# A change to a kernel

A Trainium2 kernel in Tile for eight cores. Each change is traced through the code before it is run; then its result is given, and at the end why.

## The inputs

From the reference program:

~~~python
kernel_name = 'mk_early_fusion_d1_tok_img512_r4_732556'
~~~

The reference program's inputs, by name, type and shape, before any split over the cores:

~~~text
x: bfloat16 [16, 2, 104, 104]
txt: bfloat16 [16, 512, 128]
L0_tok_gamma: bfloat16 [10, 104, 104]
L0_tok_beta: bfloat16 [10, 104, 104]
L0_tok_W: bfloat16 [128, 10, 8, 8]
L0_tok_b: bfloat16 [128]
L0_attn_log_decay: bfloat16 [128]
L0_attn_mix_w: bfloat16 [128, 128]
L0_attn_mix_b: bfloat16 [128]
L0_ffn_Wg: bfloat16 [128, 8]
L0_ffn_Wgu: bfloat16 [8, 128, 512]
L0_ffn_bgu: bfloat16 [8, 512]
L0_ffn_Wd: bfloat16 [8, 256, 128]
L0_ffn_bd: bfloat16 [8, 128]
~~~

## The kernel

This version passes the check below.

~~~python
from concourse import bass, mybir
F32 = mybir.dt.float32
BF16 = mybir.dt.bfloat16
ACTF = mybir.ActivationFunctionType
ALU = mybir.AluOpType
AX = mybir.AxisListType
NE = 8
GROUPS = [list(range(8))]
def input_shard_spec():
    ax = ("core_a", "core_b", "hbm")
    return {"x": (ax, None, None, None), "txt": (ax, None, None)}
def kernel(tc, ins, outs):
    nc = tc.nc
    x, txt = ins["x"], ins["txt"]
    gamma, beta = ins["L0_tok_gamma"], ins["L0_tok_beta"]
    W, tok_b = ins["L0_tok_W"], ins["L0_tok_b"]
    ld, mixw, mixb = ins["L0_attn_log_decay"], ins["L0_attn_mix_w"], ins["L0_attn_mix_b"]
    Wg, Wgu, bgu = ins["L0_ffn_Wg"], ins["L0_ffn_Wgu"], ins["L0_ffn_bgu"]
    Wd, bd = ins["L0_ffn_Wd"], ins["L0_ffn_bd"]
    out = outs[0]
    with (
        tc.sbuf_pool(name="const", bufs=1) as cp,
        tc.sbuf_pool(name="work", bufs=2) as wp,
        tc.psum_pool(name="ps", bufs=2) as pp,
        tc.tile_pool(name="dram", bufs=1, space=bass.MemoryType.DRAM) as dp,
    ):
        XS = cp.tile([104, 3, 4, 112], BF16, name="XS")
        GB = cp.tile([104, 2, 10, 104], BF16, name="GB")
        Wn = cp.tile([128, 10, 8, 8], BF16, name="Wn")
        TX = cp.tile([128, 2, 4, 128], BF16, name="TX")
        ldb = cp.tile([128, 128], BF16, name="ldb")
        cols = cp.tile([128, 3], BF16, name="cols")
        mwn = cp.tile([128, 128], BF16, name="mwn")
        wg_n = cp.tile([128, NE], BF16, name="wg_n")
        wgr = cp.tile([128, NE, 512], BF16, name="wgr")
        wgu = cp.tile([128, NE, 512], BF16, name="wgu")
        wd = cp.tile([128, NE, 2, 128], BF16, name="wd")
        bdp = cp.tile([128, 128], BF16, name="bdp")
        bgp = cp.tile([128, 512], BF16, name="bgp")
        ones_b = cp.tile([128, 512], BF16, name="ones_b")
        nc.vector.memset(ones_b[:], 1.0)
        nc.vector.memset(XS[96:104, 1], 0.0)
        nc.vector.memset(XS[0:4, 2], 0.0)
        nc.gpsimd.memset(XS[:, :, :, 0:4], 0.0)
        nc.gpsimd.memset(XS[:, :, :, 108:112], 0.0)
        xh_ = x[:].rearrange("b c h w -> h (b c) w")
        nc.scalar.dma_start(out=GB[:, 0], in_=gamma[:].rearrange("c h w -> h c w"))
        nc.sync.dma_start(out=XS[:, 0, :, 4:108], in_=xh_)
        nc.sync.dma_start(out=XS[0:100, 1, :, 4:108], in_=xh_[4:104])
        nc.scalar.dma_start(out=XS[4:104, 2, :, 4:108], in_=xh_[0:100])
        nc.sync.dma_start(out=Wn[:].rearrange("e c h w -> e (c h w)"), in_=W[:].rearrange("e c h w -> e (c h w)"))
        nc.scalar.dma_start(out=ldb[:], in_=ld[:].partition_broadcast(128))
        nc.sync.dma_start(out=TX[:], in_=txt[:].rearrange("b (p j) c -> p b j c", j=4))
        nc.sync.dma_start(out=cols[:, 0:1], in_=ld[:].rearrange("(p o) -> p o", o=1))
        nc.sync.dma_start(out=GB[:, 1], in_=beta[:].rearrange("c h w -> h c w"))
        nc.sync.dma_start(out=cols[:, 1:2], in_=tok_b[:].rearrange("(p o) -> p o", o=1))
        nc.sync.dma_start(out=cols[:, 2:3], in_=mixb[:].rearrange("(p o) -> p o", o=1))
        nc.sync.dma_start(out=mwn[:], in_=mixw[:, :])
        nc.sync.dma_start(out=wg_n[:], in_=Wg[:, :])
        nc.gpsimd.memset(bgp[:], 0.0)
        nc.gpsimd.memset(bdp[:], 0.0)
        nc.sync.dma_start(out=bgp[0:NE], in_=bgu[:, :])
        nc.sync.dma_start(out=wgr[:], in_=Wgu[:].rearrange("e d h -> d e h"))
        nc.sync.dma_start(out=wd[:], in_=Wd[:].rearrange("e (c h) d -> h e c d", c=2))
        nc.sync.dma_start(out=bdp[0:NE], in_=bd[:, :])
        warm = pp.tile([128, 512], F32, tag="acc", bufs=1, name="warm")
        for k in range(9):
            nc.tensor.matmul(warm[:], lhsT=ones_b[:, 0:128], rhs=ones_b[:], start=True, stop=True)
        idf = cp.tile([128, 128], F32, name="idf")
        idb = cp.tile([128, 128], BF16, name="idb")
        nc.gpsimd.affine_select(out=idb[:], in_=ones_b[:, 0:128], pattern=[[-1, 128]], compare_op=ALU.is_equal,
                                fill=0.0, base=0, channel_multiplier=1)
        mh = cp.tile([128, 4], F32, name="mh")
        nc.gpsimd.memset(mh[:], -0.5)
        Aw = cp.tile([104, 2, 128], BF16, name="Aw")
        nc.gpsimd.memset(Aw[:, 1], -2.0)
        nc.gpsimd.affine_select(out=Aw[:, 1], in_=Aw[:, 1], pattern=[[0, 128]], compare_op=ALU.is_ge, fill=-1.0,
                                base=-4, channel_multiplier=1)
        nc.gpsimd.affine_select(out=Aw[:, 1], in_=Aw[:, 1], pattern=[[0, 128]], compare_op=ALU.is_ge, fill=-1.0,
                                base=99, channel_multiplier=-1)
        nc.vector.tensor_scalar(out=Aw[:, 0], in0=Aw[:, 1], scalar1=-2.0, scalar2=1.0, op0=ALU.mult, op1=ALU.add)
        nt = cp.tile([128, 6], F32, name="nt")
        nc.gpsimd.iota(nt[:, 0:4], pattern=[[-1, 4]], base=-169, channel_multiplier=-4,
                       allow_small_or_imprecise_dtypes=True)
        nc.gpsimd.iota(nt[:, 4:6], pattern=[[-128, 2]], base=0, channel_multiplier=-1,
                       allow_small_or_imprecise_dtypes=True)
        it = cp.tile([128, 512 + 169], F32, name="it")
        nc.gpsimd.iota(it[:, 0:512], pattern=[[1, 4], [4, 128]], base=-511, channel_multiplier=0,
                       allow_small_or_imprecise_dtypes=True)
        nc.gpsimd.iota(it[:, 512:681], pattern=[[1, 169]], base=-680, channel_multiplier=0,
                       allow_small_or_imprecise_dtypes=True)
        spb = cp.tile([128, 128], F32, name="spb")
        spc = cp.tile([128, 1], F32, name="spc")
        ps = cp.tile([128, 6, 128], BF16, name="ps")
        pt = cp.tile([128, 681], F32, name="pt")
        nc.vector.tensor_scalar(out=spb[:], in0=ldb[:], scalar1=-30.0, scalar2=None, op0=ALU.max)
        nc.vector.tensor_scalar(out=spc[:], in0=cols[:, 0:1], scalar1=-30.0, scalar2=None, op0=ALU.max)
        for sp in (spb, spc):
            nc.scalar.activation(out=sp[:], in_=sp[:], func=ACTF.Exp, scale=-1.0)
        for sp in (spb, spc):
            nc.scalar.activation(out=sp[:], in_=sp[:], func=ACTF.Ln, bias=1.0)
        for i in (4, 5, 0, 1, 2, 3):
            nc.scalar.activation(out=ps[:, i], in_=spb[:], func=ACTF.Exp, scale=nt[:, i:i + 1])
        nc.scalar.activation(out=pt[:], in_=it[:], func=ACTF.Exp, scale=spc[:])
        Wp = cp.tile([128, 8, 10, 8], BF16, name="Wp")
        nc.gpsimd.tensor_copy(out=Wp[:], in_=Wn[:].rearrange("e c h w -> e h c w"))
        WT = cp.tile([80, 8, 128], BF16, name="WT")
        for q in range(2):
            pw = pp.tile([128, 4, 128], BF16, tag="m", name="pw")
            for k in range(4):
                nc.tensor.transpose(out=pw[0:80, k], in_=Wp[:, q * 4 + k].rearrange("e c w -> e (c w)"),
                                    identity=idb[:])
            nc.scalar.activation(out=WT[:, q * 4:q * 4 + 4], in_=pw[0:80], func=ACTF.Copy)
        XG = cp.tile([104, 4, 13, 10, 8], BF16, name="XG")
        XT = cp.tile([80, 4, 13, 104], BF16, name="XT")
        def to_patches(k):
            for lo, hi in ((0, 7), (7, 13)):
                pxt = pp.tile([128, 7, 104], BF16, tag="u", bufs=3, name="pxt")
                for t in range(lo, hi):
                    nc.tensor.transpose(out=pxt[0:80, t - lo], in_=XG[:, k, t].rearrange("p c w -> p (c w)"),
                                        identity=idb[0:104, 0:104])
                if lo == 0:
                    nc.scalar.activation(out=XT[:, k, lo:hi], in_=pxt[0:80, 0:hi - lo], func=ACTF.Copy)
                else:
                    nc.vector.tensor_copy(out=XT[:, k, lo:hi], in_=pxt[0:80, 0:hi - lo])
        SH = [(0, 4), (1, 0), (1, 8), (2, 0), (2, 8)]
        for b in range(2):
            for s_, (rb, o) in enumerate(SH):
                nc.vector.tensor_tensor(
                    out=XG[:, b, :, 2 * s_:2 * s_ + 2].rearrange("p t c w -> p c t w"),
                    in0=XS[:, rb, 2 * b:2 * b + 2, o:o + 104].rearrange("p c (t w) -> p c t w", w=8),
                    in1=GB[:, 0, 2 * s_:2 * s_ + 2].rearrange("p c (t w) -> p c t w", w=8), op=ALU.mult)
            to_patches(b)
        for k in range(2):
            nc.gpsimd.tensor_copy(out=XG[:, 2 + k].rearrange("p t c w -> p c t w"),
                                  in_=GB[:, k].rearrange("p c (t w) -> p c t w", w=8))
            to_patches(2 + k)
        SQ = cp.tile([104, 4, 104], BF16, name="SQ")
        X0 = XS[:, 0, :, 4:108]
        nc.scalar.activation(out=SQ[:], in_=X0, func=ACTF.Square)
        st = cp.tile([128, 2, 2], F32, name="st")
        for k, src in enumerate((X0, SQ[:])):
            pst = pp.tile([128, 4, 104], F32, tag="m", name="pst")
            nc.tensor.matmul(pst[:], lhsT=Aw[:, 0], rhs=src, start=True, stop=False, skip_group_check=True)
            nc.tensor.matmul(pst[:, :, 0:4], lhsT=Aw[:, 1], rhs=src[:, :, 0:4], start=False, stop=False,
                             skip_group_check=True)
            nc.tensor.matmul(pst[:, :, 100:104], lhsT=Aw[:, 1], rhs=src[:, :, 100:104], start=False, stop=True,
                             skip_group_check=True)
            nc.vector.tensor_reduce(out=st[:, k], in_=pst[:].rearrange("p (b c) w -> p b (c w)", b=2), axis=AX.X,
                                    op=ALU.add)
        NPIX = 10.0 * 104 * 104
        sm = cp.tile([128, 8], F32, name="sm")
        nc.vector.tensor_scalar(out=sm[:, 0:2], in0=st[:, 0], scalar1=1.0 / NPIX, scalar2=None, op0=ALU.mult)
        nc.vector.tensor_tensor(out=sm[:, 6:8], in0=sm[:, 0:2], in1=sm[:, 0:2], op=ALU.mult)
        nc.vector.tensor_scalar(out=sm[:, 2:4], in0=st[:, 1], scalar1=1.0 / NPIX, scalar2=1e-7, op0=ALU.mult,
                                op1=ALU.add)
        nc.vector.tensor_tensor(out=sm[:, 2:4], in0=sm[:, 2:4], in1=sm[:, 6:8], op=ALU.subtract)
        nc.gpsimd.tensor_tensor(out=sm[:, 4:6], in0=sm[:, 2:4], in1=mh[:, 0:2], op=ALU.pow)
        nc.vector.scalar_tensor_tensor(out=sm[:, 6:8], in0=sm[:, 0:2], scalar=-1.0, in1=sm[:, 4:6], op0=ALU.mult,
                                       op1=ALU.mult)
        def conv(dst, k, n):
            for q in range(8):
                nc.tensor.matmul(dst.rearrange("p b (y t) -> p b y t", t=13), lhsT=WT[:, q],
                                 rhs=XT[:, k:k + n].rearrange("p b t (y h) -> p b y t h", h=8)[:, :, :, :, q],
                                 start=q == 0, stop=q == 7)
        colf = cp.tile([128, 3], F32, name="colf")
        nc.vector.tensor_copy(out=colf[:], in_=cols[:])
        pgb = pp.tile([128, 2, 169], F32, tag="g", name="pgb")
        conv(pgb[:], 2, 2)
        cG = cp.tile([128, 169], F32, name="cG")
        cB = cp.tile([128, 169], F32, name="cB")
        nc.scalar.activation(out=cG[:], in_=pgb[:, 0], func=ACTF.Copy)
        nc.scalar.activation(out=cB[:], in_=pgb[:, 1], func=ACTF.Identity, bias=colf[:, 1:2])
        hT = cp.tile([128, 2, 256], F32, name="hT")
        nc.gpsimd.memset(hT[:, :, 169:256], 0.0)
        nc.vector.tensor_copy(out=idf[:], in_=idb[:])
        cc_ = cp.tile([128, 2, 169], F32, name="cc_")
        def ln_stats(src, n, key):
            bs = wp.tile([128, 4, 6], F32, tag="bs", name="bs" + key)
            mv = wp.tile([128, 4, 2], F32, tag="mv", bufs=3, name="mv" + key)
            ve = wp.tile([128, 4], F32, tag="ve", name="ve" + key)
            rs = wp.tile([128, 4], F32, tag="rs", bufs=3, name="rs" + key)
            for i in range(n):
                nc.vector.bn_stats(out=bs[:, i], in_=src[:, i])
            for i in range(n):
                nc.vector.bn_aggr(out=mv[:, i], in_=bs[:, i])
            nc.vector.tensor_scalar(out=ve[:, 0:n], in0=mv[:, 0:n, 1], scalar1=1e-5, scalar2=None, op0=ALU.add)
            for i in range(0, n, 2):
                nc.gpsimd.tensor_tensor(out=rs[:, i:i + 2], in0=ve[:, i:i + 2], in1=mh[:, i:i + 2], op=ALU.pow)
            return mv, rs
        def ln_u(src, n, psb, key):
            mv, rs = ln_stats(src, n, key)
            xh = wp.tile([128, 4, 128], F32, tag="xh", name="xh" + key)
            u = cp.tile([128, n, 128], BF16, name="u" + key)
            for i in range(n):
                nc.vector.scalar_tensor_tensor(out=xh[:, i], in0=src[:, i], scalar=mv[:, i, 0:1], in1=ps[:, psb + i],
                                               op0=ALU.subtract, op1=ALU.mult)
            for i in range(n):
                nc.vector.tensor_scalar(out=u[:, i], in0=xh[:, i], scalar1=rs[:, i:i + 1], scalar2=None,
                                        op0=ALU.mult)
            return u
        uI = []
        carry = cp.tile([128, 2], F32, name="carry")
        def image(b):
            pxc = pp.tile([128, 1, 169], F32, tag="g", name="pxc")
            conv(pxc[:], b, 1)
            nc.vector.scalar_tensor_tensor(out=cc_[:, b], in0=cG[:], scalar=sm[:, 6 + b:7 + b], in1=cB[:],
                                           op0=ALU.mult, op1=ALU.add)
            nc.vector.scalar_tensor_tensor(out=hT[:, b, 0:169], in0=pxc[:, 0], scalar=sm[:, 4 + b:5 + b],
                                           in1=cc_[:, b], op0=ALU.mult, op1=ALU.add)
            ph = pp.tile([128, 2, 128], F32, tag="m", name="ph")
            for i in range(2):
                nc.tensor.transpose(out=ph[:, i], in_=hT[:, b, i * 128:(i + 1) * 128], identity=idf[:])
            u = ln_u(ph, 2, 4, f"I{b}")
            pca = pp.tile([128, 1], F32, tag="u", bufs=3, name="pca")
            for i in range(2):
                nc.tensor.matmul(pca[:], lhsT=u[:, i], rhs=ones_b[:, 0:1], start=i == 0, stop=i == 1)
            nc.vector.tensor_copy(out=carry[:, b:b + 1], in_=pca[:])
            uI.append(u)
        image(0)
        mwT = cp.tile([128, 128], BF16, name="mwT")
        MBC = cp.tile([128, 128], BF16, name="MBC")
        nc.vector.tensor_copy(out=MBC[:], in_=cols[:, 2:3].to_broadcast([128, 128]))
        pw = pp.tile([128, 128], BF16, tag="m", name="pw")
        nc.tensor.transpose(out=pw[:], in_=mwn[:], identity=idb[:])
        nc.vector.tensor_copy(out=mwT[:], in_=pw[:])
        pM = pp.tile([128, 2, NE], F32, tag="m", name="pM")
        nc.tensor.matmul(pM[:, 0], lhsT=mwn[:], rhs=wg_n[:], start=True, stop=True)
        nc.tensor.matmul(pM[:, 1], lhsT=ones_b[:, 0:128], rhs=wg_n[:], start=True, stop=True)
        Mh = cp.tile([128, NE], BF16, name="Mh")
        Ml = cp.tile([128, NE], BF16, name="Ml")
        sWg = cp.tile([128, NE], F32, name="sWg")
        wgf = cp.tile([128, NE], F32, name="wgf")
        nc.vector.tensor_copy(out=Mh[:], in_=pM[:, 0])
        nc.vector.tensor_tensor(out=Ml[:], in0=pM[:, 0], in1=Mh[:], op=ALU.subtract)
        nc.vector.tensor_copy(out=sWg[:], in_=pM[:, 1])
        nc.vector.tensor_copy(out=wgf[:], in_=wg_n[:])
        trit = cp.tile([128, 4, 4, 128], BF16, name="trit")
        for j in range(4):
            nc.gpsimd.affine_select(out=trit[:, j].rearrange("p a b -> p (a b)"), in_=ones_b[:],
                                    pattern=[[1, 4], [4, 128]], compare_op=ALU.is_ge, fill=0.0, base=-j,
                                    channel_multiplier=-4)
        TT = cp.tile([128, 2, 512], BF16, name="TT")
        def text(b):
            u = ln_u(TX[:, b], 4, 0, f"T{b}")
            ptt = pp.tile([128, 512], BF16, tag="u", bufs=3, name="ptt")
            for j in range(4):
                nc.tensor.transpose(out=ptt[:, j * 128:(j + 1) * 128], in_=TX[:, b, j], identity=idb[:])
            nc.scalar.activation(out=TT[:, b], in_=ptt[:], func=ACTF.Copy)
            return u
        tri = cp.tile([128, 2, 169], BF16, name="tri")
        for i in range(2):
            nc.gpsimd.affine_select(out=tri[:, i], in_=ones_b[:, 0:169], pattern=[[1, 169]], compare_op=ALU.is_ge,
                                    fill=0.0, base=-128 * i, channel_multiplier=-1)
        sel = cp.tile([128, NE, 128], BF16, name="sel")
        nc.gpsimd.memset(sel[:], 1.0)
        nc.gpsimd.affine_select(out=sel[:], in_=sel[:], pattern=[[-1, NE], [0, 128]], compare_op=ALU.is_equal,
                                fill=0.0, base=0, channel_multiplier=1)
        se0 = cp.tile([128, NE, 128], BF16, name="se0")
        nc.gpsimd.memset(se0[:], 0.0)
        nc.gpsimd.tensor_copy(out=se0[:, :, 0:1], in_=sel[:, :, 0:1])
        fold = cp.tile([128, 128], BF16, name="fold")
        nc.gpsimd.tensor_copy(out=fold[:], in_=idb[:])
        nc.gpsimd.memset(fold[0:1, :], -1.0)
        nc.gpsimd.memset(fold[:, 0:1], 0.0)
        TIL = [(128 * j, 128) for j in range(4)]
        TII = [(0, 128), (128, 41), (169, 128), (297, 41)]
        def bc4(t, n=NE):
            return t.rearrange("p (o c) -> p o c", o=1).to_broadcast([128, 4, n])
        def attn(key, tiles, N, y, hterm, urgent):
            ve_ = nc.vector if urgent else nc.gpsimd
            pm = pp.tile([128, 4, 128], F32, tag="m", name="pm" + key)
            pl = pp.tile([128, 4, NE], F32, tag="m", name="pl" + key)
            x2 = cp.tile([128, 4, 128], BF16, name="x2" + key)
            nc.gpsimd.memset(x2[:, :, 0:1], 1.0)
            cb = cp.tile([128, 4, 128], BF16, name="cb" + key)
            nc.gpsimd.memset(cb[:], 0.0)
            for dst, rb, rf, ry in ((pm, idb[:], idf[:], [mwT]), (pl, wg_n[:], wgf[:], [Mh, Ml])):
                for i in range(4):
                    lh, r = hterm(i, rb, rf)
                    nc.tensor.matmul(dst[:, i], lhsT=lh, rhs=r, start=i == 0, stop=False, skip_group_check=True)
                    nc.tensor.matmul(dst[:, i], lhsT=MBC[:], rhs=rb, start=False, stop=False, skip_group_check=True)
                for i in range(4):
                    for r in ry:
                        nc.tensor.matmul(dst[:, i], lhsT=y(i), rhs=r[:], start=False, stop=i == 3 and r is ry[-1],
                                         skip_group_check=True)
            mv, rs = ln_stats(pm, 4, "2" + key)
            h2 = cp.tile([128, 4, 128], F32, name="h2" + key)
            nc.scalar.activation(out=h2[:], in_=pm[:], func=ACTF.Copy)
            for i in range(4):
                src = pm if urgent else h2
                ve_.tensor_scalar(out=x2[:, i, 1:128], in0=src[:, i, 1:128], scalar1=mv[:, i, 0:1],
                                  scalar2=rs[:, i:i + 1], op0=ALU.subtract, op1=ALU.mult)
            lg = wp.tile([128, 4, NE], F32, tag="lg", name="lg" + key)
            mx = wp.tile([128, 4, 8], F32, tag="mx", name="mx" + key)
            hs = wp.tile([128, 4, 1], F32, tag="hs", name="hs" + key)
            dl = wp.tile([128, 4, NE], F32, tag="dl", name="dl" + key)
            mk = wp.tile([128, 4, NE], F32, tag="mk", name="mk" + key)
            ve_.tensor_tensor(out=mk[:], in0=mv[:, :, 0:1].to_broadcast([128, 4, NE]), in1=bc4(sWg[:]), op=ALU.mult)
            nc.vector.tensor_tensor(out=lg[:], in0=pl[:], in1=mk[:], op=ALU.subtract)
            for i in range(4):
                nc.vector.max(out=mx[:, i], in_=lg[:, i])
            ve_.tensor_tensor(out=hs[:], in0=mx[:, :, 0:1], in1=mx[:, :, 1:2], op=ALU.add)
            ve_.tensor_scalar(out=hs[:], in0=hs[:], scalar1=0.5, scalar2=None, op0=ALU.mult)
            ve_.tensor_tensor(out=dl[:], in0=lg[:], in1=hs[:].to_broadcast([128, 4, NE]), op=ALU.subtract)
            ve_.tensor_tensor(out=dl[:], in0=dl[:],
                              in1=rs[:].rearrange("p (a o) -> p a o", o=1).to_broadcast([128, 4, NE]), op=ALU.mult)
            nc.scalar.activation(out=dl[:], in_=dl[:], func=ACTF.Tanh)
            nc.vector.tensor_tensor(out=mk[:], in0=lg[:], in1=mx[:, :, 1:2].to_broadcast([128, 4, NE]), op=ALU.is_ge)
            ve_.tensor_scalar(out=dl[:], in0=dl[:], scalar1=0.5, scalar2=0.5, op0=ALU.mult, op1=ALU.add)
            ve_.tensor_tensor(out=cb[:, :, 0:NE], in0=dl[:], in1=mk[:], op=ALU.mult)
            def tok(t):
                return t[:] if N == 512 else t[:, 0:340].rearrange("p (b t) -> p b t", b=2)[:, :, 0:169]
            def sb(t):
                return t[:] if N == 512 else t[:].rearrange("p (b t) -> p b t", b=2)
            px = pp.tile([128, 512], BF16, tag="m", name="px" + key)
            for i, (o, m) in enumerate(tiles):
                o += N != 512 and i > 1
                nc.tensor.transpose(out=px[:, o:o + m], in_=x2[0:m, i], identity=idb[0:m, 0:m])
            xb = cp.tile([128, N], BF16, name="xb" + key)
            nc.scalar.activation(out=sb(xb), in_=tok(px), func=ACTF.Copy)
            pcT = pp.tile([128, 512], BF16, tag="m", name="pcT" + key)
            for i, (o, m) in enumerate(tiles):
                o += N != 512 and i > 1
                nc.tensor.transpose(out=pcT[:, o:o + m], in_=cb[0:m, i], identity=idb[0:m, 0:m])
            cT = cp.tile([128, N], BF16, name="cT" + key)
            nc.vector.tensor_copy(out=sb(cT), in_=tok(pcT))
            bc = cp.tile([128, NE, N], BF16, name="bc" + key)
            cD = dp.tile([NE, N], BF16, name="cD" + key)
            nc.sync.dma_start(out=cD[:], in_=cT[0:NE, :])
            for e in range(0, NE, 2):
                nc.sync.dma_start(out=bc[:, e:e + 2], in_=cD[e:e + 2, :].partition_broadcast(128))
            return h2, xb, cT, bc
        def attn_text(b, u, urgent):
            pc = pp.tile([128, 512], F32, tag="m", name=f"pcT{b}")
            for j in range(4):
                nc.tensor.matmul(pc[:], lhsT=u[:, j], rhs=trit[:, j].rearrange("p a b -> p (a b)"), start=j == 0,
                                 stop=j == 3)
            y = cp.tile([128, 512], BF16, name=f"yT{b}")
            nc.vector.scalar_tensor_tensor(out=y[:], in0=pc[:], scalar=carry[:, b:b + 1], in1=pt[:, 0:512],
                                           op0=ALU.add, op1=ALU.mult)
            return attn(f"T{b}", TIL, 512, lambda i: y[:, i * 128:(i + 1) * 128],
                        lambda i, rb, rf: (TT[:, b, i * 128:(i + 1) * 128], rb), urgent)
        def attn_image():
            pc = pp.tile([128, 2, 256], F32, tag="m", name="pcI")
            for b in range(2):
                for i in range(2):
                    nc.tensor.matmul(pc[:, b, 0:169], lhsT=uI[b][:, i], rhs=tri[:, i], start=b == 0 and i == 0,
                                     stop=b == 1 and i == 1, skip_group_check=True)
            y = cp.tile([128, 2, 256], BF16, name="yI")
            nc.gpsimd.memset(y[:, :, 169:256], 0.0)
            for b in range(2):
                nc.vector.tensor_tensor(out=y[:, b, 0:169], in0=pc[:, b, 0:169], in1=pt[:, 512:681], op=ALU.mult)
            return attn("I", TII, 338, lambda i: y[:, i // 2, i % 2 * 128:i % 2 * 128 + 128],
                        lambda i, rb, rf: (hT[:, i // 2, i % 2 * 128:i % 2 * 128 + 128], rf), False)
        u0 = text(0)
        g0 = attn_text(0, u0, True)
        for e in range(NE):
            pf = pp.tile([128, 512], F32, tag="u", bufs=3, name="pf")
            nc.tensor.matmul(pf[:], lhsT=fold[:], rhs=wgr[:, e], start=True, stop=False)
            nc.tensor.matmul(pf[:], lhsT=se0[:, e], rhs=bgp[:], start=False, stop=True)
            nc.scalar.activation(out=wgu[:, e], in_=pf[:], func=ACTF.Copy)
        u1 = text(1)
        image(1)
        g1 = attn_text(1, u1, False)
        gI = attn_image()
        def ffn(key, tiles, N, h2, xb, cT, bc, osb, nsel):
            acc = pp.tile([128, 4, 128], F32, tag="acc", bufs=1, name="acc" + key)
            for i, (o, m) in enumerate(tiles):
                nc.tensor.matmul(acc[0:m, i], lhsT=cT[:, o:o + m], rhs=bdp[:], start=i == 0, stop=False,
                                 skip_group_check=True)
            pend = []
            def down(last=False):
                e, c, h = pend.pop(0)
                for i, (o, m) in enumerate(tiles):
                    nc.tensor.matmul(acc[0:m, i], lhsT=h[:, o:o + m], rhs=wd[:, e, c], start=False,
                                     stop=last and i == len(tiles) - 1, skip_group_check=True)
            def make_xc(e):
                xc = wp.tile([128, 512], BF16, tag="xc", bufs=3, name="xc" + key)
                if e < nsel:
                    pb = pp.tile([128, 512], F32, tag="m", name="pb" + key)
                    nc.tensor.matmul(pb[:, 0:N], lhsT=sel[:, e], rhs=cT[:], start=True, stop=True)
                    nc.vector.tensor_tensor(out=xc[:, 0:N], in0=pb[:, 0:N], in1=xb[:], op=ALU.mult)
                else:
                    nc.gpsimd.tensor_tensor(out=xc[:, 0:N], in0=bc[:, e], in1=xb[:], op=ALU.mult)
                return xc
            nxt = make_xc(0)
            for e in range(NE):
                xc = nxt
                for c in range(2):
                    g = pp.tile([128, 512], F32, tag="g", name="g" + key)
                    u = pp.tile([128, 512], F32, tag="u", bufs=3, name="u" + key)
                    nc.tensor.matmul(g[:, 0:N], lhsT=wgu[:, e, c * 128:c * 128 + 128], rhs=xb[:], start=True,
                                     stop=True)
                    nc.tensor.matmul(u[:, 0:N], lhsT=wgu[:, e, 256 + c * 128:384 + c * 128], rhs=xc[:, 0:N],
                                     start=True, stop=True)
                    s = wp.tile([128, 512], BF16, tag="s", bufs=3, name="s" + key)
                    nc.scalar.activation(out=s[:, 0:N], in_=g[:, 0:N], func=ACTF.Silu)
                    h = wp.tile([128, 512], BF16, tag="h", bufs=4, name="h" + key)
                    nc.vector.tensor_tensor(out=h[:, 0:N], in0=u[:, 0:N], in1=s[:, 0:N], op=ALU.mult)
                    pend.append((e, c, h))
                    if c == 0 and e + 1 < NE:
                        nxt = make_xc(e + 1)
                    if len(pend) > 2:
                        down()
            down()
            down(last=True)
            if tiles is TIL:
                nc.vector.tensor_tensor(out=osb[:], in0=acc[:], in1=h2[:], op=ALU.add)
            else:
                for k, m in ((0, 128), (1, 41)):
                    nc.vector.tensor_tensor(
                        out=osb[0:m].rearrange("p (b k) c -> p b k c", k=2)[:, :, k],
                        in0=acc[0:m].rearrange("p (b k) c -> p b k c", k=2)[:, :, k],
                        in1=h2[0:m].rearrange("p (b k) c -> p b k c", k=2)[:, :, k], op=ALU.add)
        oI = cp.tile([128, 4, 128], BF16, name="oI")
        oT = [cp.tile([128, 4, 128], BF16, name=f"oT{b}") for b in range(2)]
        nc.gpsimd.memset(oI[:], 0.0)
        aI = cp.tile([128, 8, 512], BF16, name="aI")
        aT = [cp.tile([128, 8, 512], BF16, name=f"aT{b}") for b in range(2)]
        def gather(dst, src):
            with tc.collective(replica_groups=GROUPS, shared_outs=[dst[:]], sems=1) as cc:
                (recv,) = cc.sems
                cc.remote_dma_broadcast_einops(dst[:], src, remote_sem=recv, repeat="R p f -> S p R f")
                cc.wait_inc(recv, 16, acquire=[dst[:]])
        def store_text(b):
            gather(aT[b], oT[b][:].rearrange("p i c -> p (i c)"))
            nc.sync.dma_start(
                out=out[:].rearrange("(r b) t c -> b r t c", b=2)[b, :, 169:681].rearrange("r (p j) c -> p r (j c)", j=4),
                in_=aT[b][:])
        ov = out[:].rearrange("(r b) t c -> b t r c", b=2)
        ffn("T0", TIL, 512, *g0, oT[0], 3)
        store_text(0)
        ffn("T1", TIL, 512, *g1, oT[1], 0)
        store_text(1)
        ffn("I", TII, 338, *gI, oI, 0)
        gather(aI, oI[:].rearrange("p i c -> p (i c)"))
        for b in range(2):
            for k, (t0, m) in enumerate(((0, 128), (128, 41))):
                i = 2 * b + k
                nc.sync.dma_start(out=ov[b, t0:t0 + m], in_=aI[0:m, :, i * 128:(i + 1) * 128])
~~~

## The check

Each version is built for the chip and then run in the instruction-level simulator with its race detector on. The run must end, and the outputs must be finite and agree with the reference within bounds. A version can fail by a data race, a semaphore race, a deadlock, NaN or inf, wrong values, a read of memory that it has not written, or a refusal by the build. The simulator fills memory that was never written with NaN and refuses most reads of bytes that still belong to an earlier tile. Tile gives a tile its slot at its first write; tiles of one tag take their slots in the order in which the code first writes them, while other ready work may be reordered; a deadlock over slots is found when the kernel is built.

## Change 1, to the kernel above

~~~diff
--- before.py
+++ after.py
@@ -37,32 +37,35 @@
         wd = cp.tile([128, NE, 2, 128], BF16, name="wd")
         bdp = cp.tile([128, 128], BF16, name="bdp")
         bgp = cp.tile([128, 512], BF16, name="bgp")
-        ones_b = cp.tile([128, 512], BF16, name="ones_b")
-        nc.vector.memset(ones_b[:], 1.0)
         nc.vector.memset(XS[96:104, 1], 0.0)
         nc.vector.memset(XS[0:4, 2], 0.0)
         nc.gpsimd.memset(XS[:, :, :, 0:4], 0.0)
         nc.gpsimd.memset(XS[:, :, :, 108:112], 0.0)
-        xh_ = x[:].rearrange("b c h w -> h (b c) w")
-        nc.scalar.dma_start(out=GB[:, 0], in_=gamma[:].rearrange("c h w -> h c w"))
-        nc.sync.dma_start(out=XS[:, 0, :, 4:108], in_=xh_)
-        nc.sync.dma_start(out=XS[0:100, 1, :, 4:108], in_=xh_[4:104])
-        nc.scalar.dma_start(out=XS[4:104, 2, :, 4:108], in_=xh_[0:100])
-        nc.sync.dma_start(out=Wn[:].rearrange("e c h w -> e (c h w)"), in_=W[:].rearrange("e c h w -> e (c h w)"))
-        nc.scalar.dma_start(out=ldb[:], in_=ld[:].partition_broadcast(128))
-        nc.sync.dma_start(out=TX[:], in_=txt[:].rearrange("b (p j) c -> p b j c", j=4))
-        nc.sync.dma_start(out=cols[:, 0:1], in_=ld[:].rearrange("(p o) -> p o", o=1))
-        nc.sync.dma_start(out=GB[:, 1], in_=beta[:].rearrange("c h w -> h c w"))
-        nc.sync.dma_start(out=cols[:, 1:2], in_=tok_b[:].rearrange("(p o) -> p o", o=1))
-        nc.sync.dma_start(out=cols[:, 2:3], in_=mixb[:].rearrange("(p o) -> p o", o=1))
-        nc.sync.dma_start(out=mwn[:], in_=mixw[:, :])
-        nc.sync.dma_start(out=wg_n[:], in_=Wg[:, :])
+        ones_b = cp.tile([128, 512], BF16, name="ones_b")
+        nc.vector.memset(ones_b[:], 1.0)
         nc.gpsimd.memset(bgp[:], 0.0)
         nc.gpsimd.memset(bdp[:], 0.0)
-        nc.sync.dma_start(out=bgp[0:NE], in_=bgu[:, :])
-        nc.sync.dma_start(out=wgr[:], in_=Wgu[:].rearrange("e d h -> d e h"))
-        nc.sync.dma_start(out=wd[:], in_=Wd[:].rearrange("e (c h) d -> h e c d", c=2))
-        nc.sync.dma_start(out=bdp[0:NE], in_=bd[:, :])
+        xh_ = x[:].rearrange("b c h w -> h (b c) w")
+        with tc.manual_schedule(engines={mybir.EngineType.SP, mybir.EngineType.Activation}):
+            nc.scalar.dma_start(out=GB[:, 0], in_=gamma[:].rearrange("c h w -> h c w"))
+            nc.sync.dma_start(out=XS[:, 0, :, 4:108], in_=xh_)
+            nc.scalar.dma_start(out=XS[0:100, 1, :, 4:108], in_=xh_[4:104])
+            nc.sync.dma_start(out=XS[4:104, 2, :, 4:108], in_=xh_[0:100])
+            nc.sync.dma_start(out=ldb[:], in_=ld[:].partition_broadcast(128))
+            nc.sync.dma_start(out=GB[:, 1], in_=beta[:].rearrange("c h w -> h c w"))
+            nc.sync.dma_start(out=Wn[:].rearrange("e c h w -> e (c h w)"),
+                              in_=W[:].rearrange("e c h w -> e (c h w)"))
+            nc.sync.dma_start(out=cols[:, 0:1], in_=ld[:].rearrange("(p o) -> p o", o=1))
+            nc.sync.dma_start(out=TX[:], in_=txt[:].rearrange("b (p j) c -> p b j c", j=4))
+            nc.sync.dma_start(out=cols[:, 1:2], in_=tok_b[:].rearrange("(p o) -> p o", o=1))
+            nc.sync.dma_start(out=cols[:, 2:3], in_=mixb[:].rearrange("(p o) -> p o", o=1))
+            nc.sync.dma_start(out=mwn[:], in_=mixw[:, :])
+            nc.sync.dma_start(out=wg_n[:], in_=Wg[:, :])
+            nc.sync.dma_start(out=bgp[0:NE], in_=bgu[:, :])
+            nc.sync.dma_start(out=wgr[:, 0:4], in_=Wgu[0:4].rearrange("e d h -> d e h"))
+            nc.sync.dma_start(out=wgr[:, 4:8], in_=Wgu[4:8].rearrange("e d h -> d e h"))
+            nc.sync.dma_start(out=wd[:], in_=Wd[:].rearrange("e (c h) d -> h e c d", c=2))
+            nc.sync.dma_start(out=bdp[0:NE], in_=bd[:, :])
         warm = pp.tile([128, 512], F32, tag="acc", bufs=1, name="warm")
         for k in range(9):
             nc.tensor.matmul(warm[:], lhsT=ones_b[:, 0:128], rhs=ones_b[:], start=True, stop=True)
@@ -93,12 +96,8 @@
         spc = cp.tile([128, 1], F32, name="spc")
         ps = cp.tile([128, 6, 128], BF16, name="ps")
         pt = cp.tile([128, 681], F32, name="pt")
-        nc.vector.tensor_scalar(out=spb[:], in0=ldb[:], scalar1=-30.0, scalar2=None, op0=ALU.max)
-        nc.vector.tensor_scalar(out=spc[:], in0=cols[:, 0:1], scalar1=-30.0, scalar2=None, op0=ALU.max)
-        for sp in (spb, spc):
-            nc.scalar.activation(out=sp[:], in_=sp[:], func=ACTF.Exp, scale=-1.0)
-        for sp in (spb, spc):
-            nc.scalar.activation(out=sp[:], in_=sp[:], func=ACTF.Ln, bias=1.0)
+        nc.scalar.activation(out=spb[:], in_=ldb[:], func=ACTF.Softplus, scale=-1.0)
+        nc.scalar.activation(out=spc[:], in_=cols[:, 0:1], func=ACTF.Softplus, scale=-1.0)
         for i in (4, 5, 0, 1, 2, 3):
             nc.scalar.activation(out=ps[:, i], in_=spb[:], func=ACTF.Exp, scale=nt[:, i:i + 1])
         nc.scalar.activation(out=pt[:], in_=it[:], func=ACTF.Exp, scale=spc[:])
@@ -119,7 +118,7 @@
                 for t in range(lo, hi):
                     nc.tensor.transpose(out=pxt[0:80, t - lo], in_=XG[:, k, t].rearrange("p c w -> p (c w)"),
                                         identity=idb[0:104, 0:104])
-                if lo == 0:
+                if k >= 2:
                     nc.scalar.activation(out=XT[:, k, lo:hi], in_=pxt[0:80, 0:hi - lo], func=ACTF.Copy)
                 else:
                     nc.vector.tensor_copy(out=XT[:, k, lo:hi], in_=pxt[0:80, 0:hi - lo])
@@ -171,8 +170,10 @@
         cB = cp.tile([128, 169], F32, name="cB")
         nc.scalar.activation(out=cG[:], in_=pgb[:, 0], func=ACTF.Copy)
         nc.scalar.activation(out=cB[:], in_=pgb[:, 1], func=ACTF.Identity, bias=colf[:, 1:2])
-        hT = cp.tile([128, 2, 256], F32, name="hT")
-        nc.gpsimd.memset(hT[:, :, 169:256], 0.0)
+        hT = cp.tile([128, 384], F32, name="hT")
+        hP = cp.tile([128, 2, 128], F32, name="hP")
+        nc.gpsimd.memset(hT[:, 338:384], 0.0)
+        nc.gpsimd.memset(hP[:], 0.0)
         nc.vector.tensor_copy(out=idf[:], in_=idb[:])
         cc_ = cp.tile([128, 2, 169], F32, name="cc_")
         def ln_stats(src, n, key):
@@ -186,8 +187,13 @@
                 nc.vector.bn_aggr(out=mv[:, i], in_=bs[:, i])
             nc.vector.tensor_scalar(out=ve[:, 0:n], in0=mv[:, 0:n, 1], scalar1=1e-5, scalar2=None, op0=ALU.add)
             for i in range(0, n, 2):
-                nc.gpsimd.tensor_tensor(out=rs[:, i:i + 2], in0=ve[:, i:i + 2], in1=mh[:, i:i + 2], op=ALU.pow)
+                nc.gpsimd.tensor_tensor(out=rs[:, i:min(i + 2, n)], in0=ve[:, i:min(i + 2, n)], in1=mh[:, i:min(i + 2, n)], op=ALU.pow)
             return mv, rs
+        def neg_mean(mv, rs, key):
+            nm = wp.tile([128, 4], F32, tag="nm", name="nm" + key)
+            nc.vector.scalar_tensor_tensor(out=nm[:], in0=mv[:, :, 0], scalar=-1.0, in1=rs[:], op0=ALU.mult,
+                                           op1=ALU.mult)
+            return nm
         def ln_u(src, n, psb, key):
             mv, rs = ln_stats(src, n, key)
             xh = wp.tile([128, 4, 128], F32, tag="xh", name="xh" + key)
@@ -206,13 +212,14 @@
             conv(pxc[:], b, 1)
             nc.vector.scalar_tensor_tensor(out=cc_[:, b], in0=cG[:], scalar=sm[:, 6 + b:7 + b], in1=cB[:],
                                            op0=ALU.mult, op1=ALU.add)
-            nc.vector.scalar_tensor_tensor(out=hT[:, b, 0:169], in0=pxc[:, 0], scalar=sm[:, 4 + b:5 + b],
+            nc.vector.scalar_tensor_tensor(out=hT[:, b * 169:(b + 1) * 169], in0=pxc[:, 0], scalar=sm[:, 4 + b:5 + b],
                                            in1=cc_[:, b], op0=ALU.mult, op1=ALU.add)
-            ph = pp.tile([128, 2, 128], F32, tag="m", name="ph")
-            for i in range(2):
-                nc.tensor.transpose(out=ph[:, i], in_=hT[:, b, i * 128:(i + 1) * 128], identity=idf[:])
+            nc.scalar.activation(out=hP[:, b, 0:41], in_=hT[:, b * 169 + 128:b * 169 + 169], func=ACTF.Copy)
+            ph = pp.tile([128, 2, 128], F32, tag="g" if b == 0 else "m", name="ph")
+            nc.tensor.transpose(out=ph[:, 0], in_=hT[:, b * 169:b * 169 + 128], identity=idf[:])
+            nc.tensor.transpose(out=ph[:, 1], in_=hP[:, b], identity=idf[:])
             u = ln_u(ph, 2, 4, f"I{b}")
-            pca = pp.tile([128, 1], F32, tag="u", bufs=3, name="pca")
+            pca = pp.tile([128, 1], F32, tag="g" if b == 0 else "m", name="pca")
             for i in range(2):
                 nc.tensor.matmul(pca[:], lhsT=u[:, i], rhs=ones_b[:, 0:1], start=i == 0, stop=i == 1)
             nc.vector.tensor_copy(out=carry[:, b:b + 1], in_=pca[:])
@@ -242,8 +249,15 @@
                                     channel_multiplier=-4)
         TT = cp.tile([128, 2, 512], BF16, name="TT")
         def text(b):
-            u = ln_u(TX[:, b], 4, 0, f"T{b}")
-            ptt = pp.tile([128, 512], BF16, tag="u", bufs=3, name="ptt")
+            mv, rs = ln_stats(TX[:, b], 4, f"T{b}")
+            nm = neg_mean(mv, rs, f"T{b}")
+            xh = wp.tile([128, 4, 128], BF16, tag="xhb", name=f"xhT{b}")
+            u = cp.tile([128, 4, 128], BF16, name=f"uT{b}")
+            for i in range(4):
+                nc.scalar.activation(out=xh[:, i], in_=TX[:, b, i], func=ACTF.Identity, scale=rs[:, i:i + 1],
+                                     bias=nm[:, i:i + 1])
+            nc.vector.tensor_tensor(out=u[:], in0=xh[:], in1=ps[:, 0:4], op=ALU.mult)
+            ptt = pp.tile([128, 512], BF16, tag="u" if b == 0 else "m", bufs=3 if b == 0 else 2, name="ptt")
             for j in range(4):
                 nc.tensor.transpose(out=ptt[:, j * 128:(j + 1) * 128], in_=TX[:, b, j], identity=idb[:])
             nc.scalar.activation(out=TT[:, b], in_=ptt[:], func=ACTF.Copy)
@@ -264,67 +278,69 @@
         nc.gpsimd.memset(fold[0:1, :], -1.0)
         nc.gpsimd.memset(fold[:, 0:1], 0.0)
         TIL = [(128 * j, 128) for j in range(4)]
-        TII = [(0, 128), (128, 41), (169, 128), (297, 41)]
-        def bc4(t, n=NE):
-            return t.rearrange("p (o c) -> p o c", o=1).to_broadcast([128, 4, n])
+        TII = [(0, 128), (128, 128), (256, 82)]
         def attn(key, tiles, N, y, hterm, urgent):
+            n = len(tiles)
             ve_ = nc.vector if urgent else nc.gpsimd
-            pm = pp.tile([128, 4, 128], F32, tag="m", name="pm" + key)
-            pl = pp.tile([128, 4, NE], F32, tag="m", name="pl" + key)
+            t1, n1, t2, n2 = ("g", 2, "u", 3) if urgent else ("m", 2, "m", 2)
+            pm = pp.tile([128, 4, 128], F32, tag=t1, bufs=n1, name="pm" + key)
+            pl = pp.tile([128, 4, NE], F32, tag=t1, bufs=n1, name="pl" + key)
             x2 = cp.tile([128, 4, 128], BF16, name="x2" + key)
             nc.gpsimd.memset(x2[:, :, 0:1], 1.0)
             cb = cp.tile([128, 4, 128], BF16, name="cb" + key)
             nc.gpsimd.memset(cb[:], 0.0)
             for dst, rb, rf, ry in ((pm, idb[:], idf[:], [mwT]), (pl, wg_n[:], wgf[:], [Mh, Ml])):
-                for i in range(4):
+                for i in range(n):
                     lh, r = hterm(i, rb, rf)
                     nc.tensor.matmul(dst[:, i], lhsT=lh, rhs=r, start=i == 0, stop=False, skip_group_check=True)
                     nc.tensor.matmul(dst[:, i], lhsT=MBC[:], rhs=rb, start=False, stop=False, skip_group_check=True)
-                for i in range(4):
+                for i in range(n):
                     for r in ry:
-                        nc.tensor.matmul(dst[:, i], lhsT=y(i), rhs=r[:], start=False, stop=i == 3 and r is ry[-1],
-                                         skip_group_check=True)
-            mv, rs = ln_stats(pm, 4, "2" + key)
+                        nc.tensor.matmul(dst[:, i], lhsT=y[:, i * 128:(i + 1) * 128], rhs=r[:], start=False,
+                                         stop=i == n - 1 and r is ry[-1], skip_group_check=True)
+            mv, rs = ln_stats(pm, n, "2" + key)
             h2 = cp.tile([128, 4, 128], F32, name="h2" + key)
-            nc.scalar.activation(out=h2[:], in_=pm[:], func=ACTF.Copy)
-            for i in range(4):
-                src = pm if urgent else h2
-                ve_.tensor_scalar(out=x2[:, i, 1:128], in0=src[:, i, 1:128], scalar1=mv[:, i, 0:1],
-                                  scalar2=rs[:, i:i + 1], op0=ALU.subtract, op1=ALU.mult)
-            lg = wp.tile([128, 4, NE], F32, tag="lg", name="lg" + key)
-            mx = wp.tile([128, 4, 8], F32, tag="mx", name="mx" + key)
-            hs = wp.tile([128, 4, 1], F32, tag="hs", name="hs" + key)
-            dl = wp.tile([128, 4, NE], F32, tag="dl", name="dl" + key)
-            mk = wp.tile([128, 4, NE], F32, tag="mk", name="mk" + key)
-            ve_.tensor_tensor(out=mk[:], in0=mv[:, :, 0:1].to_broadcast([128, 4, NE]), in1=bc4(sWg[:]), op=ALU.mult)
-            nc.vector.tensor_tensor(out=lg[:], in0=pl[:], in1=mk[:], op=ALU.subtract)
-            for i in range(4):
+            nm = wp.tile([128, 4], F32, tag="nm", name="nm2" + key)
+            nc.vector.scalar_tensor_tensor(out=nm[:, 0:n], in0=mv[:, 0:n, 0], scalar=-1.0, in1=rs[:, 0:n],
+                                           op0=ALU.mult, op1=ALU.mult)
+            for i in range(n):
+                if urgent and i < 2:
+                    nc.vector.tensor_scalar(out=x2[:, i, 1:128], in0=pm[:, i, 1:128], scalar1=mv[:, i, 0:1],
+                                            scalar2=rs[:, i:i + 1], op0=ALU.subtract, op1=ALU.mult)
+                else:
+                    nc.scalar.activation(out=x2[:, i, 1:128], in_=pm[:, i, 1:128], func=ACTF.Identity,
+                                         scale=rs[:, i:i + 1], bias=nm[:, i:i + 1])
+            lg = wp.tile([128, 4, NE], F32, tag="lg", name="lg" + key)[:, 0:n]
+            mx = wp.tile([128, 4, 8], F32, tag="mx", name="mx" + key)[:, 0:n]
+            hs = wp.tile([128, 4, 1], F32, tag="hs", name="hs" + key)[:, 0:n]
+            dl = wp.tile([128, 4, NE], F32, tag="dl", name="dl" + key)[:, 0:n]
+            mk = wp.tile([128, 4, NE], F32, tag="mk", name="mk" + key)[:, 0:n]
+            B = [128, n, NE]
+            ve_.tensor_tensor(out=mk, in0=mv[:, 0:n, 0:1].to_broadcast(B),
+                              in1=sWg[:].rearrange("p (o c) -> p o c", o=1).to_broadcast(B), op=ALU.mult)
+            nc.vector.tensor_tensor(out=lg, in0=pl[:, 0:n], in1=mk, op=ALU.subtract)
+            for i in range(n):
                 nc.vector.max(out=mx[:, i], in_=lg[:, i])
-            ve_.tensor_tensor(out=hs[:], in0=mx[:, :, 0:1], in1=mx[:, :, 1:2], op=ALU.add)
-            ve_.tensor_scalar(out=hs[:], in0=hs[:], scalar1=0.5, scalar2=None, op0=ALU.mult)
-            ve_.tensor_tensor(out=dl[:], in0=lg[:], in1=hs[:].to_broadcast([128, 4, NE]), op=ALU.subtract)
-            ve_.tensor_tensor(out=dl[:], in0=dl[:],
-                              in1=rs[:].rearrange("p (a o) -> p a o", o=1).to_broadcast([128, 4, NE]), op=ALU.mult)
-            nc.scalar.activation(out=dl[:], in_=dl[:], func=ACTF.Tanh)
-            nc.vector.tensor_tensor(out=mk[:], in0=lg[:], in1=mx[:, :, 1:2].to_broadcast([128, 4, NE]), op=ALU.is_ge)
-            ve_.tensor_scalar(out=dl[:], in0=dl[:], scalar1=0.5, scalar2=0.5, op0=ALU.mult, op1=ALU.add)
-            ve_.tensor_tensor(out=cb[:, :, 0:NE], in0=dl[:], in1=mk[:], op=ALU.mult)
-            def tok(t):
-                return t[:] if N == 512 else t[:, 0:340].rearrange("p (b t) -> p b t", b=2)[:, :, 0:169]
-            def sb(t):
-                return t[:] if N == 512 else t[:].rearrange("p (b t) -> p b t", b=2)
-            px = pp.tile([128, 512], BF16, tag="m", name="px" + key)
+            ve_.tensor_tensor(out=hs, in0=mx[:, :, 0:1], in1=mx[:, :, 1:2], op=ALU.add)
+            ve_.tensor_scalar(out=hs, in0=hs, scalar1=0.5, scalar2=None, op0=ALU.mult)
+            ve_.tensor_tensor(out=dl, in0=lg, in1=hs.to_broadcast(B), op=ALU.subtract)
+            ve_.tensor_tensor(out=dl, in0=dl, in1=rs[:, 0:n].rearrange("p (a o) -> p a o", o=1).to_broadcast(B),
+                              op=ALU.mult)
+            nc.scalar.activation(out=dl, in_=dl, func=ACTF.Tanh)
+            nc.vector.tensor_tensor(out=mk, in0=lg, in1=mx[:, :, 1:2].to_broadcast(B), op=ALU.is_ge)
+            ve_.tensor_scalar(out=dl, in0=dl, scalar1=0.5, scalar2=0.5, op0=ALU.mult, op1=ALU.add)
+            ve_.tensor_tensor(out=cb[:, 0:n, 0:NE], in0=dl, in1=mk, op=ALU.mult)
+            px = pp.tile([128, 512], BF16, tag=t2, bufs=n2, name="px" + key)
             for i, (o, m) in enumerate(tiles):
-                o += N != 512 and i > 1
                 nc.tensor.transpose(out=px[:, o:o + m], in_=x2[0:m, i], identity=idb[0:m, 0:m])
             xb = cp.tile([128, N], BF16, name="xb" + key)
-            nc.scalar.activation(out=sb(xb), in_=tok(px), func=ACTF.Copy)
-            pcT = pp.tile([128, 512], BF16, tag="m", name="pcT" + key)
+            nc.scalar.activation(out=xb[:], in_=px[:, 0:N], func=ACTF.Copy)
+            nc.scalar.activation(out=h2[:, 0:n], in_=pm[:, 0:n], func=ACTF.Copy)
+            pcT = pp.tile([128, 512], BF16, tag=t2, bufs=n2, name="pcT" + key)
             for i, (o, m) in enumerate(tiles):
-                o += N != 512 and i > 1
                 nc.tensor.transpose(out=pcT[:, o:o + m], in_=cb[0:m, i], identity=idb[0:m, 0:m])
             cT = cp.tile([128, N], BF16, name="cT" + key)
-            nc.vector.tensor_copy(out=sb(cT), in_=tok(pcT))
+            nc.vector.tensor_copy(out=cT[:], in_=pcT[:, 0:N])
             bc = cp.tile([128, NE, N], BF16, name="bc" + key)
             cD = dp.tile([NE, N], BF16, name="cD" + key)
             nc.sync.dma_start(out=cD[:], in_=cT[0:NE, :])
@@ -332,31 +348,30 @@
                 nc.sync.dma_start(out=bc[:, e:e + 2], in_=cD[e:e + 2, :].partition_broadcast(128))
             return h2, xb, cT, bc
         def attn_text(b, u, urgent):
-            pc = pp.tile([128, 512], F32, tag="m", name=f"pcT{b}")
+            pc = pp.tile([128, 512], F32, tag="u" if urgent else "m", bufs=3 if urgent else 2, name=f"pcT{b}")
             for j in range(4):
                 nc.tensor.matmul(pc[:], lhsT=u[:, j], rhs=trit[:, j].rearrange("p a b -> p (a b)"), start=j == 0,
                                  stop=j == 3)
             y = cp.tile([128, 512], BF16, name=f"yT{b}")
             nc.vector.scalar_tensor_tensor(out=y[:], in0=pc[:], scalar=carry[:, b:b + 1], in1=pt[:, 0:512],
                                            op0=ALU.add, op1=ALU.mult)
-            return attn(f"T{b}", TIL, 512, lambda i: y[:, i * 128:(i + 1) * 128],
-                        lambda i, rb, rf: (TT[:, b, i * 128:(i + 1) * 128], rb), urgent)
+            return attn(f"T{b}", TIL, 512, y, lambda i, rb, rf: (TT[:, b, i * 128:(i + 1) * 128], rb), urgent)
         def attn_image():
-            pc = pp.tile([128, 2, 256], F32, tag="m", name="pcI")
+            pc = pp.tile([128, 2, 169], F32, tag="m", name="pcI")
             for b in range(2):
                 for i in range(2):
-                    nc.tensor.matmul(pc[:, b, 0:169], lhsT=uI[b][:, i], rhs=tri[:, i], start=b == 0 and i == 0,
+                    nc.tensor.matmul(pc[:, b], lhsT=uI[b][:, i], rhs=tri[:, i], start=b == 0 and i == 0,
                                      stop=b == 1 and i == 1, skip_group_check=True)
-            y = cp.tile([128, 2, 256], BF16, name="yI")
-            nc.gpsimd.memset(y[:, :, 169:256], 0.0)
-            for b in range(2):
-                nc.vector.tensor_tensor(out=y[:, b, 0:169], in0=pc[:, b, 0:169], in1=pt[:, 512:681], op=ALU.mult)
-            return attn("I", TII, 338, lambda i: y[:, i // 2, i % 2 * 128:i % 2 * 128 + 128],
-                        lambda i, rb, rf: (hT[:, i // 2, i % 2 * 128:i % 2 * 128 + 128], rf), False)
+            y = cp.tile([128, 384], BF16, name="yI")
+            nc.gpsimd.memset(y[:, 338:384], 0.0)
+            nc.vector.tensor_tensor(
+                out=y[:, 0:338].rearrange("p (b t) -> p b t", b=2), in0=pc[:],
+                in1=pt[:, 512:681].rearrange("p (o t) -> p o t", o=1).to_broadcast([128, 2, 169]), op=ALU.mult)
+            return attn("I", TII, 338, y, lambda i, rb, rf: (hT[:, i * 128:(i + 1) * 128], rf), False)
         u0 = text(0)
         g0 = attn_text(0, u0, True)
         for e in range(NE):
-            pf = pp.tile([128, 512], F32, tag="u", bufs=3, name="pf")
+            pf = pp.tile([128, 512], F32, tag="m", name="pf")
             nc.tensor.matmul(pf[:], lhsT=fold[:], rhs=wgr[:, e], start=True, stop=False)
             nc.tensor.matmul(pf[:], lhsT=se0[:, e], rhs=bgp[:], start=False, stop=True)
             nc.scalar.activation(out=wgu[:, e], in_=pf[:], func=ACTF.Copy)
@@ -378,7 +393,7 @@
             def make_xc(e):
                 xc = wp.tile([128, 512], BF16, tag="xc", bufs=3, name="xc" + key)
                 if e < nsel:
-                    pb = pp.tile([128, 512], F32, tag="m", name="pb" + key)
+                    pb = pp.tile([128, 512], F32, tag="u", bufs=3, name="pb" + key)
                     nc.tensor.matmul(pb[:, 0:N], lhsT=sel[:, e], rhs=cT[:], start=True, stop=True)
                     nc.vector.tensor_tensor(out=xc[:, 0:N], in0=pb[:, 0:N], in1=xb[:], op=ALU.mult)
                 else:
@@ -405,18 +420,12 @@
                         down()
             down()
             down(last=True)
-            if tiles is TIL:
-                nc.vector.tensor_tensor(out=osb[:], in0=acc[:], in1=h2[:], op=ALU.add)
-            else:
-                for k, m in ((0, 128), (1, 41)):
-                    nc.vector.tensor_tensor(
-                        out=osb[0:m].rearrange("p (b k) c -> p b k c", k=2)[:, :, k],
-                        in0=acc[0:m].rearrange("p (b k) c -> p b k c", k=2)[:, :, k],
-                        in1=h2[0:m].rearrange("p (b k) c -> p b k c", k=2)[:, :, k], op=ALU.add)
-        oI = cp.tile([128, 4, 128], BF16, name="oI")
+            for lo, hi, m in ((0, 4, 128),) if tiles is TIL else ((0, 2, 128), (2, 3, 82)):
+                nc.vector.tensor_tensor(out=osb[0:m, lo:hi], in0=acc[0:m, lo:hi], in1=h2[0:m, lo:hi], op=ALU.add)
+        oI = cp.tile([128, 3, 128], BF16, name="oI")
         oT = [cp.tile([128, 4, 128], BF16, name=f"oT{b}") for b in range(2)]
         nc.gpsimd.memset(oI[:], 0.0)
-        aI = cp.tile([128, 8, 512], BF16, name="aI")
+        aI = cp.tile([128, 8, 384], BF16, name="aI")
         aT = [cp.tile([128, 8, 512], BF16, name=f"aT{b}") for b in range(2)]
         def gather(dst, src):
             with tc.collective(replica_groups=GROUPS, shared_outs=[dst[:]], sems=1) as cc:
@@ -435,7 +444,6 @@
         store_text(1)
         ffn("I", TII, 338, *gI, oI, 0)
         gather(aI, oI[:].rearrange("p i c -> p (i c)"))
-        for b in range(2):
-            for k, (t0, m) in enumerate(((0, 128), (128, 41))):
-                i = 2 * b + k
-                nc.sync.dma_start(out=ov[b, t0:t0 + m], in_=aI[0:m, :, i * 128:(i + 1) * 128])
+        for (b, t0, t1, i, p0, p1) in ((0, 0, 128, 0, 0, 128), (0, 128, 169, 1, 0, 41), (1, 0, 87, 1, 41, 128),
+                                       (1, 87, 169, 2, 0, 82)):
+            nc.sync.dma_start(out=ov[b, t0:t1], in_=aI[p0:p1, :, i * 128:(i + 1) * 128])
~~~

### Trace

1. Hunks in order.
 - Load hunk: `ones_b`, `bgp` and `bdp` memsets move ahead of the loads. The loads sit in `tc.manual_schedule` for SP and Activation, two change queue, and `wgr` is split in halves.
 - Softplus replaces max/Exp/Ln for `spb`, `spc`.
 - `to_patches` chooses its copy engine by `k`.
 - `hT` becomes [128,384]; `hP` [128,2,128] is new.
 - `ln_stats` clips with `min(i + 2, n)`; `neg_mean` and tag "nm" are new.
 - `image`: flat `hT`, `hP`, and `ph`/`pca` on "g" or "m".
 - `text`: ScalarE normalisation, tag "xhb", `ptt` on "u" or "m".
 - `attn`: n tiles, PSUM tags by `urgent`, later `h2` copy, image tokens packed as 128+128+82.
 - `attn_text`/`attn_image`: `pc` tags, flat `y`. `pf` moves to "m", `pb` to "u".
 - `ffn` tail, `oI`, `aI`, and the final stores use three tiles.

2. Loads. Does a DMA overlap a memset that might land later? `memset(XS[96:104, 1])` overlaps `XS[0:100, 1, :, 4:108]` in partitions 96-99. The memset is traced first, so Tile records the write-after-write and gives the ACT queue a wait. `XS[4:104, 2]` and `XS[0:4, 2]` are disjoint, and columns 0:4 and 108:112 lie outside 4:108. `bgp[0:NE]` and `bdp[0:NE]` follow full memsets on GpSimd, now traced earlier. None of those memsets waits on a DMA, so a fixed SP/ACT order cannot close a cycle. `wgr[:, 0:4]` and `wgr[:, 4:8]` cover all eight experts with matching `Wgu` slices. Every former load is still present.

3. Softplus. `func=ACTF.Softplus, scale=-1.0` on `ldb` gives ln(1+exp(-ld)), which is what Exp with scale -1 then Ln with bias 1 gave. The clamp only mattered for ld below -30. Both outputs are F32 and fully written: `spb` from `ldb` [128,128], `spc` from `cols[:, 0:1]`. Is the function available in a table set? The Trainium skill's ScalarE page lists some functions and ends in an ellipsis, so it does not say. This remains open, a risk of a build refusal or of accuracy.

4. PSUM totals. Tags are "acc" 1, "m" 2, "u" 3, "g" 2, which is 8 banks of 2 KiB. Every altered tile keeps its tag's count: `bufs=3 if b == 0 else 2` pairs 3 with "u" and 2 with "m", and `t1, n1, t2, n2` pair likewise. The total stays eight banks.

5. Slot order on "g": `pgb`, `pxc`, `ph`, `pca` for image 0, then `pmT0`, `plT0`, then `pxc` of image 1, then the ffn `g` tiles. `ph` needs `pgb` free, which follows the `cG` and `cB` copies. `pca` needs `pxc` free, which follows the `hT` write, and `ph` already depends on that write. `pmT0` needs `ph` free after the `xh` loop, and `plT0` needs `pca` free after the carry copy. Image 1's `pxc` needs `pl` free after `lg` or `pm` free after `h2`; neither waits on image 1. No cycle appears.

6. Slot order on "m" for T1: `ptt`, `ph`, `pca`, `pcT1`, `pm`, `pl`, `px`, `pcT`. `pl` takes the slot freed when `y` has read `pcT1`, and `y` precedes both in code. Now `px` is first written before the `h2` copy, while `pm` is still held. Does `px` wait on `pm`? `px` needs `cb` no more than it needs `x2`, and `pl` is freed by `lg`, earlier in code, so one of the two slots is free. `pcT` then follows the `xb` read of `px` and the `h2` read of `pm`. The image round repeats the pattern with `pcI` in front. Even if `px` had to take `pm`'s slot, the `h2` copy depends on `pm` alone and is ready work that can run.

7. "u" with `pb`: in ffn T0 the order is `pb0`, u, `pb1`, u, u, `pb2`, u and so on. Each `pb` is freed by its multiply into `xc`, each u by its multiply into `h`. `pend` holds at most three `h` tiles against `bufs=4`. It advances.

8. Image packing. `hT[:, b * 169:(b + 1) * 169]` writes 0:169 and 169:338; the memset writes 338:384. Tile 2 reads 256:384, all written. `y` is 0:338 from the multiply plus 338:384 zeros. `ph[:, 1]` transposes `hP[:, b]`: the full memset, then 0:41 from `hT[:, b * 169 + 128:b * 169 + 169]`. Padding tokens are zero rows, so u there is 0 times a finite rsqrt. For b=1, `ph[:, 0]` reads 169:297, all image 1. This closes on written bytes.

9. `pcI` [128,2,169] takes 1352 bytes, one bank. `start` at b=0,i=0 clears the bank's bits, and image 1's first matmul overwrites its own columns 169:338. `pm` and `pl` start at i=0 and stop at `i == n - 1`; their later tiles own distinct columns.

10. bf16 transposes into `px`/`pcT` land at 0, 128 and 256 with counts 128, 128, 82, all even starts and counts. The PSUM page warns of odd counts for 2-byte transposes; the old 41-column tiles needed an offset of one, and removing that offset is consistent here. `px[:, 0:338]` is exactly the written range.

11. `ln_stats` with n=3: pow on 0:2 and 2:3; `ve[:, 0:3]` is written. `nm[:, 0:n]` reads only `mv[:, 0:n, 0]` and `rs[:, 0:n]`. In `neg_mean` all four columns exist because text uses n=4. The `x2` activation computes rs·x − mean·rs with fp32 [128,1] operands. VectorE (i<2) and ScalarE (i≥2) both read the bank of `pm`; Tile serializes a same-bank pair of engines. GpSimd operands `mk`, `hs`, `dl`, `lg` are all SBUF, and `pl` is read by VectorE. `x2[:, 3]` for the image is never read.

12. Sliced handles: `lg[:, i]`, `mx[:, :, 0:1]` and `hs.to_broadcast(B)` act on access patterns, with shapes [128,3,8] and [128,3,1]. `bc4` has no remaining caller.

13. Text precision: `xh` becomes BF16 before the product with `ps`, which is already BF16. One more rounding of about 2^-9 per element, averaged through the sum; a small growth in error.

14. ffn tail: `acc[0:82, 2:3]` matches what the m=82 matmuls write, and `oI` is zeroed first. The gather source is 384 wide and `aI` is [128,8,384].

15. Stores: 0:128 is tile 0. Tokens 128:169 are tile 1 rows 0:41. Image 1 tokens 0:87 are flat 169:256, tile 1 rows 41:128. Tokens 87:169 are flat 256:338, tile 2 rows 0:82. Counts 128, 41, 87, 82 agree.

16. Space: `hP` adds 1 KiB and "xhb" 2 KiB, while `aI` gives back 2 KiB and `hT`, `yI` and `oI` about 1 KiB. Growth is near zero.

17. Weighing: no ordering, slot or coverage fault was found. The riskiest new access is `hT[:, 256:384]` for tile 2, closed by `nc.gpsimd.memset(hT[:, 338:384], 0.0)`. What stays open is Softplus support, then the added rounding. The forecast is a pass.

Verdict before the run: it passes the check (chance of passing: 73 in 100).

### Result

The version passed the check.

## Why change 1 passed

A near version read memory that it had not written, or went out of bounds:

~~~text
concourse.bass_interp.WorkerFailure: Worker process crashed during simulation: 1 (exit code 1), 2 (exit code 1), 3 (exit code 1), 4 (exit code 1), 5 (exit code 1), 6 (exit code 1), 7 (exit code 1), 8 (exit code 1)
Worker 1 raised RuntimeError: Attempt to read data for sbuf tensor ve2I_772 (id: 121) accessed memory that's potentially conflicting with
- ve2T0_473 (line 182, id: 74)
(The other workers' errors are in this exception's `raised`, and on stderr.)
~~~

From that version to this one:

~~~diff
--- before.py
+++ after.py
@@ -188,5 +188,5 @@
             nc.vector.tensor_scalar(out=ve[:, 0:n], in0=mv[:, 0:n, 1], scalar1=1e-5, scalar2=None, op0=ALU.add)
             for i in range(0, n, 2):
-                nc.gpsimd.tensor_tensor(out=rs[:, i:i + 2], in0=ve[:, i:i + 2], in1=mh[:, i:i + 2], op=ALU.pow)
+                nc.gpsimd.tensor_tensor(out=rs[:, i:min(i + 2, n)], in0=ve[:, i:min(i + 2, n)], in1=mh[:, i:min(i + 2, n)], op=ALU.pow)
             return mv, rs
         def neg_mean(mv, rs, key):
~~~

The weak place is the image call of `ln_stats`, now with n=3 because `TII` has three tiles. `ve[:, 0:n]` writes columns 0 to 2, while the loop `for i in range(0, n, 2)` takes i=0 and i=2. At i=2, `ve[:, i:min(i + 2, n)]` reads column 2 only.

The near version read `ve[:, 2:4]`, and column 3 of `ve2I` had no writer. Its message says a read for `ve2I` met bytes of `ve2T0`.

Tag "ve" has two slots, first written in the order I0, T0, 2T0, T1, I1, 2T1, 2I. If the slots alternate (likely), `ve2I` takes the slot held earlier by `ve2T0` and then by `veI1`. `veI1` has n=2 and wrote columns 0 and 1, so column 3 was last written by `ve2T0`, the tile named.

The check's text states the rule: most reads of bytes that still belong to an earlier tile are refused. In the kernel before the change every n was 2 or 4, so pairs of columns always fitted. The power of column 3 would land in `rs` column 3, which the image's readers, limited to `rs[:, 0:n]` or `rs[:, i:i + 1]` with i below 3, do not use. The effect on a chip was not run.

The trace in hindsight. Step 11 decided it: "pow on 0:2 and 2:3; `ve[:, 0:3]` is written" is exactly the bound the near version lacked. Step 17 ranked `hT[:, 256:384]` as riskier; its memset does cover 338:384.

Step 1 is false in "two change queue": three loads do, `XS[0:100, 1]` to scalar, `XS[4:104, 2]` and `ldb` to sync. It is also false that the `ones_b` memset moves ahead of the loads: it already stood ahead of them, and it moves behind the four `XS` memsets; only those of `bgp` and `bdp` move ahead. Step 11 is false as a general statement in "VectorE (i<2) and ScalarE (i≥2)": that split needs `urgent`; for T1 and the image ScalarE normalises every tile.

The result settles, for the build and simulator, step 3's Softplus doubt and step 13's rounding doubt. Step 3 rested on an incomplete list of functions.

To carry over. When a change gives a helper an odd tile count, run its step-of-two loops to the last trip and compare each slice's end with the columns written in that call, since a rotating slot can still hold an earlier tile's bytes there.
